# Retention layer with gated feed-forward block over 128-token tiles

A Trainium2 kernel in raw Bass, and a series of changes to it. Each change is traced through the code, then its result is given.

The kernel runs rotary retention with four heads, an output projection, a residual normalisation and a SiLU-gated feed-forward block over tiles of 128 tokens, four tiles to a sequence. Each engine walks the same slots, the first ones unrolled and the middle ones in a `Fori` loop, and one slot holds different stages of several tiles: projections of tile `s`, scores of `s - 1`, output projection of `s - 2`, down projection of `s - 6`. TensorE multiplies operands, in the projections and the feed-forward block split into high and low float32r parts, into eight PSUM banks, of which `b_rows` alternates over five stages per slot and `b_turn` is shared by the transposes. ScalarE, VectorE and gpsimd evacuate, normalise and split the results, while the sync queue loads inputs and stores outputs. Named semaphores, most of them counted per tile, order the engines, and a flag computed from the feed-forward weights chooses whether their low parts enter the products.

## The inputs

The reference program's inputs, by name, type and shape:

~~~text
L0_attn_x: float32 [8, 512, 256]
L0_attn_Wq: float32 [256, 256]
L0_attn_Wk: float32 [256, 256]
L0_attn_Wv: float32 [256, 512]
L0_attn_Wg: float32 [256, 512]
L0_attn_Wo: float32 [512, 256]
L0_attn_gn_weight: float32 [128]
L0_ffn_w_gate: int32 [768, 256]
L0_ffn_w_up: int32 [768, 256]
L0_ffn_w_down: int32 [256, 768]
~~~

## The kernel

This version passes the check below.

~~~python
from contextlib import ExitStack
import numpy as np
import concourse.bass as bass
from concourse import mybir
F32 = mybir.dt.float32
F32R = mybir.dt.float32r
I32 = mybir.dt.int32
ALU = mybir.AluOpType
ACT = mybir.ActivationFunctionType
P = 128
D = 256
KD = D // P
H = 4
DK = 64
DV = 128
V = H * DV
HID = 768
HB = HID // P
SEQ = 512
TS = SEQ // P
EPS = 1e-5
ROPE_BASE = 10000.0
SCALE = float(np.float32(1.0 / 127.0))
X1T_LAG, DOWN_LAG = 3, 6
FFN_LAG = 4
def rope_tables():
    f32 = np.float32
    inv_freq = (f32(1.0) / np.power(f32(ROPE_BASE), np.arange(0, DK, 2, dtype=f32) / f32(DK))).astype(f32)
    angle = np.outer(np.arange(SEQ, dtype=f32), inv_freq).astype(f32)
    cos, sin = np.cos(angle).astype(np.float64), np.sin(angle).astype(np.float64)
    gamma = 1.0 - np.exp2(-5.0 - np.arange(H))
    steps = np.arange(SEQ) - SEQ // 2
    decay = np.stack([gamma ** steps[:, None] * DK ** -0.5, gamma ** -steps[:, None]], 1)
    wave = np.stack([np.stack([cos, cos], 1), np.stack([-sin, sin], 1)], 1)
    full = decay[:, None, :, :, None, None] * wave[:, :, None, None]
    full = full.reshape(TS, P, 2, 2 * H * DK).transpose(1, 0, 2, 3)
    return np.ascontiguousarray(full.astype(f32))
def build_block(nc, xT, x, w_proj, w_o, gn, w_ffn, w_down, rope, out):
    tokens = x.shape[0]
    NT = tokens // P
    NSEQ = NT // TS
    LAST = NT + DOWN_LAG
    FIRST_LOOP = 2
    with ExitStack() as ctx:
        def sb(name, shape, dt=F32):
            return ctx.enter_context(nc.sbuf_tensor(name, shape, dt))
        def bank(name):
            return ctx.enter_context(nc.psum_tensor(name, [P, 512], F32))
        def sem(name):
            return ctx.enter_context(nc.semaphore(name))
        wp_hi = sb("wp_hi", [P, 3, KD, 512], F32R)
        wp_lo = sb("wp_lo", [P, 3, KD, 512], F32R)
        wo_raw = sb("wo_raw", [P, H, D])
        wo_hi = sb("wo_hi", [P, H, D], F32R)
        wo_lo = sb("wo_lo", [P, H, D], F32R)
        gn_sb = sb("gn_sb", [P, 1])
        NF = KD * 2 * HID + HB * D
        wf_int = sb("wf_int", [P, NF], I32)
        wp_raw = wf_int[:, 0:3 * KD * 512].bitcast(F32).rearrange("p (c k n) -> p c k n", c=3, k=KD)
        wf_hi = sb("wf_hi", [P, NF], F32R)
        wf_lo = sb("wf_lo", [P, NF], F32R)
        rope_sb = sb("rope_sb", [P, TS, 2, 512])
        ident = sb("ident", [P, P])
        causal = sb("causal", [P, H, P])
        ones = sb("ones", [P, P])
        eps = sb("eps", [P, H])
        half_neg = sb("half_neg", [P, H])
        wide_rows = sb("wide_rows", [P, 1])
        wide_flag = sb("wide_flag", [P, 1], I32)
        def gate_up(w, k, kind, hb):
            at = (k * 2 + kind) * HID + hb * P
            return w[:, at:at + P]
        def down_w(w, hb):
            at = KD * 2 * HID + hb * D
            return w[:, at:at + D]
        xT_raw = sb("xT_raw", [P, 2, KD, 2 * P])
        xT_hi = sb("xT_hi", [P, 2, KD, 2 * P], F32R)
        xT_lo = sb("xT_lo", [P, 2, KD, 2 * P], F32R)
        x_sb = sb("x_sb", [P, 4, D])
        rot_c = sb("rot_c", [P, 512])
        rot_s = sb("rot_s", [P, 512])
        qk = sb("qk", [P, 2, 512])
        kT = sb("kT", [P, 2, 2, P])
        qT = sb("qT", [P, 2, 2, 2, P])
        v_sb = sb("v_sb", [P, 2, V])
        g_sb = sb("g_sb", [P, 2, V])
        attn = sb("attn", [P, 2, H, P])
        state = sb("state", [P, 2, DV])
        sq = sb("sq", [P, P])
        ms = sb("ms", [P, 2, H])
        ms_eps = sb("ms_eps", [P, 2, H])
        rms = sb("rms", [P, 2, H])
        y = sb("y", [P, V])
        yT_hi = sb("yT_hi", [P, V], F32R)
        yT_lo = sb("yT_lo", [P, V], F32R)
        z1 = sb("z1", [P, D])
        st1 = sb("st1", [P, 6])
        mv1 = sb("mv1", [P, 2])
        ve1 = sb("ve1", [P, 1])
        rs1 = sb("rs1", [P, 1])
        x1 = sb("x1", [P, 4, D])
        x1_late = sb("x1_late", [P, 4, D])
        x1T_hi = sb("x1T_hi", [P, 2, KD, 2 * P], F32R)
        x1T_lo = sb("x1T_lo", [P, 2, KD, 2 * P], F32R)
        act_g = sb("act_g", [P, 2, 2 * P])
        h_full = sb("h_full", [P, 2, 2 * P])
        h_hi = sb("h_hi", [P, 2, HB, 2 * P], F32R)
        h_lo = sb("h_lo", [P, 2, HB, 2 * P], F32R)
        z2 = sb("z2", [P, D])
        st2 = sb("st2", [P, 6])
        mv2 = sb("mv2", [P, 2])
        ve2 = sb("ve2", [P, 1])
        rs2 = sb("rs2", [P, 1])
        x2 = sb("x2", [P, 2, D])
        b_rows = [bank("b_rows0"), bank("b_rows1")]
        b_turn = bank("b_turn")
        b_score = bank("b_score")
        b_o = bank("b_o")
        b_state = bank("b_state")
        b_ffn = [bank("b_ffn0"), bank("b_ffn1")]
        wp_in = [sem(f"wp_in{c}") for c in range(3)]
        wo_in, wf_in, gn_in = sem("wo_in"), sem("wf_in"), sem("gn_in")
        rope_in = [sem(f"rope_in{t}") for t in range(TS)]
        xT_in = [sem(f"xT_in{r}") for r in range(2)]
        x_in = [sem(f"x_in{r}") for r in range(2)]
        consts = sem("consts")
        wp_high, wp_split = sem("wp_high"), sem("wp_split")
        wo_scaled, wo_high, wo_split = sem("wo_scaled"), sem("wo_high"), sem("wo_split")
        filled, wf_high, wf_split = sem("filled"), sem("wf_high"), sem("wf_split")
        wide_counted, wide_summed, wide_known = sem("wide_counted"), sem("wide_summed"), sem("wide_known")
        xT_high, xT_split = sem("xT_high"), sem("xT_split")
        qk_done, v_done, g_done = sem("qk_done"), sem("v_done"), sem("g_done")
        rot_parts, rotated = sem("rot_parts"), sem("rotated")
        qkT_done, qkT_copied = sem("qkT_done"), sem("qkT_copied")
        v_copied, g_gated = sem("v_copied"), sem("g_gated")
        scores_done, masked = sem("scores_done"), sem("masked")
        o_done, state_done, state_copied = sem("o_done"), sem("state_done"), sem("state_copied")
        squared, ms_ready, rms_ready, y_ready = sem("squared"), sem("ms_ready"), sem("rms_ready"), sem("y_ready")
        yT_done, yT_high, yT_split = sem("yT_done"), sem("yT_high"), sem("yT_split")
        wo_done, z1_ready, z1_stats, z1_moments = sem("wo_done"), sem("z1_ready"), sem("z1_stats"), sem("z1_moments")
        z1_var, z1_rstd, x1_ready = sem("z1_var"), sem("z1_rstd"), sem("x1_ready")
        x1T_done, x1T_high, x1T_split = sem("x1T_done"), sem("x1T_high"), sem("x1T_split")
        x1_kept = sem("x1_kept")
        ffn_done = [sem(f"ffn_done{j}") for j in range(3)]
        silu_done = [sem(f"silu_done{j}") for j in range(3)]
        h_ready = [sem(f"h_ready{j}") for j in range(3)]
        h_high = [sem(f"h_high{j}") for j in range(3)]
        h_split = [sem(f"h_split{j}") for j in range(3)]
        down_done, z2_ready, z2_stats, z2_moments = sem("down_done"), sem("z2_ready"), sem("z2_stats"), sem("z2_moments")
        z2_var, z2_rstd, x2_ready = sem("z2_var"), sem("z2_rstd"), sem("x2_ready")
        stored = [sem(f"stored{r}") for r in range(2)]
        def exists(n, lo=0):
            return not isinstance(n, int) or lo <= n < NT
        def is_slot(s, n):
            return isinstance(s, int) and s == n
        def ffn_slot(s):
            return not isinstance(s, int) or FFN_LAG <= s < NT + FFN_LAG
        def states_to(q, t):
            return 3 * q + min(t + 1, TS - 1)
        def row_bank(t, k):
            return b_rows[(5 * t + k) % 2]
        def walk(eng, slot, first=0, loop=True):
            for s in range(first, FIRST_LOOP * TS):
                slot(s, s // TS, s % TS)
            with eng.Fori(FIRST_LOOP, NSEQ) as q:
                for t in range(TS):
                    slot(TS * q + t, q, t)
            for s in range(NT, LAST):
                slot(s, s // TS, s % TS)
        def walk_to_last(eng, slot):
            for s in range(FIRST_LOOP * TS):
                slot(s, s // TS, s % TS, s + 2 < NT)
            with eng.Fori(FIRST_LOOP, NSEQ - 1) as q:
                for t in range(TS):
                    slot(TS * q + t, q, t, True)
            for s in range(TS * (NSEQ - 1), LAST):
                slot(s, s // TS, s % TS, s + 2 < NT)
        def back(q, t, lag):
            d = t - lag
            return q + d // TS, d % TS
        block = ctx.enter_context(nc.Block())
        @block.sync
        def _(sp):
            def load_xT(pair, ring):
                sp.dma_start(xT_raw[:, ring], xT[:, :, bass.ds(pair * 2 * P, 2 * P)]).then_inc(xT_in[ring], 16)
            def load_x(pair, ring):
                rows = x[bass.ds(pair * 2 * P, 2 * P), :].rearrange("(a p) d -> p a d", p=P)
                sp.dma_start(x_sb[:, 2 * ring:2 * ring + 2, :], rows).then_inc(x_in[ring], 16)
            load_xT(0, 0)
            sp.dma_start(wp_raw[:, 0], w_proj[:, 0]).then_inc(wp_in[0], 16)
            sp.dma_start(rope_sb[:, 0], rope[:, 0]).then_inc(rope_in[0], 16)
            sp.dma_start(wp_raw[:, 1], w_proj[:, 1]).then_inc(wp_in[1], 16)
            sp.dma_start(wp_raw[:, 2], w_proj[:, 2]).then_inc(wp_in[2], 16)
            sp.dma_start(rope_sb[:, 1], rope[:, 1]).then_inc(rope_in[1], 16)
            load_xT(1, 1)
            sp.dma_start(wo_raw[:], w_o).then_inc(wo_in, 16)
            sp.dma_start(gn_sb[:], gn).then_inc(gn_in, 16)
            load_x(0, 0)
            for t in range(2, TS):
                sp.dma_start(rope_sb[:, t], rope[:, t]).then_inc(rope_in[t], 16)
            load_x(1, 1)
            sp.wait_ge(wp_split, 3)
            sp.dma_start(wf_int[:, 0:KD * 2 * HID], w_ffn).then_inc(wf_in, 16)
            sp.dma_start(wf_int[:, KD * 2 * HID:NF], w_down).then_inc(wf_in, 16)
            def slot(s, q, t):
                if t % 2 == 1:
                    ring = t // 2
                    pair = 2 * q + t // 2 + 2
                    if not isinstance(s, int) or 2 * pair < NT:
                        sp.wait_ge(xT_split, s + 1)
                        load_xT(pair, ring)
                m = s - 3
                if t % 2 == 0 and exists(m) and (not isinstance(s, int) or m + 4 < NT):
                    qm, tm = back(q, t, 3)
                    sp.wait_ge(z1_ready, m + 1)
                    load_x(2 * qm + tm // 2 + 2, tm // 2)
                n = s - DOWN_LAG
                if exists(n):
                    qn, tn = back(q, t, DOWN_LAG)
                    sp.wait_ge(x2_ready, n + 1)
                    sp.dma_start(out[bass.ds(n * P, P), :], x2[:, tn % 2, :]).then_inc(stored[tn % 2], 16)
            for s in range(0, FIRST_LOOP * TS):
                slot(s, s // TS, s % TS)
            with sp.Fori(FIRST_LOOP, NSEQ - 1) as q:
                for t in range(TS):
                    slot(TS * q + t, q, t)
            for s in range(TS * (NSEQ - 1), LAST):
                slot(s, s // TS, s % TS)
            for r in range(2):
                sp.wait_ge(stored[r], 16 * (NT // 2))
        @block.tensor
        def _(pe):
            def wait_bank(s, k, stages):
                n, banks = len(stages), 2 if len(stages) == len(row_stages) else 1
                for d in range(banks, 6 * n, banks):
                    back_slots, stage = divmod(k - d, n)
                    lag, read = stages[stage]
                    m = s + back_slots - lag
                    if exists(m):
                        pe.wait_ge(read, m + 1)
                        return
            row_stages = [(0, rot_parts), (0, v_copied), (0, g_gated), (2, z1_ready), (DOWN_LAG, z2_ready)]
            turn_stages = [(1, qkT_copied), (X1T_LAG, x1T_split), (2, yT_split)]
            def split_product(dst, stat, mov):
                n = len(stat)
                for i in range(n):
                    (sh, sl), (mh, ml) = stat[i], mov[i]
                    passes = [(sh, mh), (sh, ml), (sl, mh)]
                    passes = [p for p in passes if p[0] is not None and p[1] is not None]
                    for j, (a, b) in enumerate(passes):
                        mm = pe.matmul(dst, a, b, start=(i == 0 and j == 0),
                                       stop=(i == n - 1 and j == len(passes) - 1))
                return mm
            def slot(s, q, t, wide):
                now = exists(s)
                n1 = s - 1
                q1, t1 = back(q, t, 1)
                if exists(n1):
                    pe.wait_ge(rotated, n1 + 1)
                    wait_bank(s, 0, turn_stages)
                    for b in range(4):
                        mm = pe.transpose(b_turn[:, b * P:(b + 1) * P], qk[:, t1 % 2, b * P:(b + 1) * P], ident[:])
                    mm.then_inc(qkT_done, 1)
                def project(c, done):
                    ring, at = (t // 2) % 2, (t % 2) * P
                    stat = [(xT_hi[:, ring, k, at:at + P], xT_lo[:, ring, k, at:at + P]) for k in range(KD)]
                    mov = [(wp_hi[:, c, k, :], wp_lo[:, c, k, :]) for k in range(KD)]
                    split_product(row_bank(t, c)[:], stat, mov).then_inc(done, 1)
                if now:
                    pe.wait_ge(xT_split, s + 1)
                    if is_slot(s, 0):
                        pe.wait_ge(wp_split, 1)
                    wait_bank(s, 0, row_stages)
                    project(0, qk_done)
                if exists(n1):
                    pe.wait_ge(qkT_copied, n1 + 1)
                    if exists(n1 - 1):
                        pe.wait_ge(masked, n1)
                    for pr in range(2):
                        mm = pe.matmul(b_score[:, pr * 2 * P:(pr + 1) * 2 * P], kT[:, t1 % 2, pr, :],
                                       qT[:, t1 % 2, pr].rearrange("p a b -> p (a b)"), start=True, stop=True)
                    mm.then_inc(scores_done, 1)
                n3 = s - X1T_LAG
                if exists(n3):
                    q3, t3 = back(q, t, 3)
                    pe.wait_ge(x1_ready, n3 + 1)
                    wait_bank(s, 1, turn_stages)
                    for k in range(KD):
                        mm = pe.transpose(b_turn[:, k * P:(k + 1) * P], x1[:, (t - 3) % 4, k * P:(k + 1) * P], ident[:])
                    mm.then_inc(x1T_done, 1)
                if now:
                    if is_slot(s, 0):
                        pe.wait_ge(wp_split, 2)
                    wait_bank(s, 1, row_stages)
                    project(1, v_done)
                if exists(n1):
                    pe.wait_ge(masked, n1 + 1)
                    pe.wait_ge(v_copied, n1 + 1)
                    if exists(n1 - 1):
                        pe.wait_ge(y_ready, n1)
                    if t1 > 0:
                        pe.wait_ge(state_copied, states_to(q1, t1 - 1))
                    for h in range(H):
                        dst = b_o[:, h * DV:(h + 1) * DV]
                        if t1 > 0:
                            pe.matmul(dst, qT[:, t1 % 2, h // 2, h % 2, :], state[:, h // 2, :], start=True, stop=False)
                        mm = pe.matmul(dst, attn[:, t1 % 2, h, :], v_sb[:, t1 % 2, h * DV:(h + 1) * DV],
                                       start=(t1 == 0), stop=True)
                    mm.then_inc(o_done, 1)
                    if t1 < TS - 1:
                        if t1 == 0 and exists(n1 - 2):
                            pe.wait_ge(state_copied, states_to(q1, t1) - 1)
                        for pr in range(2):
                            mm = pe.matmul(b_state[:, pr * 256:(pr + 1) * 256],
                                           qk[:, t1 % 2, 256 + pr * P:256 + (pr + 1) * P],
                                           v_sb[:, t1 % 2, pr * 256:(pr + 1) * 256],
                                           start=(t1 == 0 and pr == 0), stop=(t1 == TS - 2),
                                           skip_group_check=True)
                        mm.then_inc(state_done, 1)
                n2 = s - 2
                q2, t2 = back(q, t, 2)
                if exists(n2):
                    pe.wait_ge(y_ready, n2 + 1)
                    wait_bank(s, 2, turn_stages)
                    for h in range(H):
                        mm = pe.transpose(b_turn[:, h * P:(h + 1) * P], y[:, h * P:(h + 1) * P], ident[:])
                    mm.then_inc(yT_done, 1)
                if now:
                    if is_slot(s, 0):
                        pe.wait_ge(wp_split, 3)
                    wait_bank(s, 2, row_stages)
                    project(2, g_done)
                def gate_up_block(j):
                    hb = 3 * (t % 2) + j
                    ring = ((t - FFN_LAG) // 2) % 2
                    dst = b_ffn[(3 * t + j) % 2]
                    f = s - FFN_LAG
                    if j == 2:
                        pe.wait_ge(h_ready[0], f + 1)
                    elif exists(f - 1):
                        pe.wait_ge(h_ready[j + 1], f)
                    mov = [(x1T_hi[:, ring, k, :], x1T_lo[:, ring, k, :]) for k in range(KD)]
                    for kind in range(2):
                        stat = [(gate_up(wf_hi, k, kind, hb), gate_up(wf_lo, k, kind, hb) if wide else None)
                                for k in range(KD)]
                        mm = split_product(dst[:, kind * 256:(kind + 1) * 256], stat, mov)
                    mm.then_inc(ffn_done[j], 1)
                if ffn_slot(s):
                    pe.wait_ge(x1T_split, s - 2 if t % 2 == 0 else s - 3)
                    gate_up_block(0)
                if exists(n2):
                    pe.wait_ge(yT_split, n2 + 1)
                    if is_slot(s, 2):
                        pe.wait_ge(wo_split, 1)
                    wait_bank(s, 3, row_stages)
                    stat = [(yT_hi[:, h * P:(h + 1) * P], yT_lo[:, h * P:(h + 1) * P]) for h in range(H)]
                    mov = [(wo_hi[:, h, :], wo_lo[:, h, :]) for h in range(H)]
                    split_product(row_bank(t, 3)[:, 0:D], stat, mov).then_inc(wo_done, 1)
                if ffn_slot(s):
                    gate_up_block(1)
                n6 = s - DOWN_LAG
                if exists(n6):
                    ring, at = ((t - DOWN_LAG) // 2) % 2, (t % 2) * P
                    for j in range(3):
                        pe.wait_ge(h_split[j], s - FFN_LAG if t % 2 == 0 else s - FFN_LAG - 1)
                    wait_bank(s, 4, row_stages)
                    stat = [(h_hi[:, ring, hb, at:at + P], h_lo[:, ring, hb, at:at + P]) for hb in range(HB)]
                    mov = [(down_w(wf_hi, hb), down_w(wf_lo, hb) if wide else None) for hb in range(HB)]
                    split_product(row_bank(t, 4)[:, 0:D], stat, mov).then_inc(down_done, 1)
                if ffn_slot(s):
                    gate_up_block(2)
            pe.wait_ge(consts, 1)
            for s in range(FFN_LAG):
                slot(s, s // TS, s % TS, False)
            pe.wait_ge(wide_counted, 1)
            pe.wait_ge(wf_split, 1)
            pe.matmul(b_ffn[0][:, 0:1], ones[:], wide_rows[:], start=True, stop=True).then_inc(wide_summed, 1)
            pe.wait_ge(wide_known, 1)
            wide = pe.value_load(wide_flag[0:1, 0:1])
            with pe.If(wide != 0):
                walk(pe, lambda s, q, t: slot(s, q, t, True), FFN_LAG)
            with pe.Else():
                walk(pe, lambda s, q, t: slot(s, q, t, False), FFN_LAG)
        @block.scalar
        def _(act):
            def xT_high_part(s, q, t):
                ring, at = t // 2, (t % 2) * P
                act.wait_ge(xT_in[ring], 16 * (q + 1))
                if exists(s - 4):
                    act.wait_ge(g_done, s - 3)
                act.copy(xT_hi[:, ring, :, at:at + P], xT_raw[:, ring, :, at:at + P]).then_inc(xT_high, 1)
            xT_high_part(0, 0, 0)
            xT_high_part(1, 0, 1)
            for c in range(3):
                act.wait_ge(wp_in[c], 16)
                act.copy(wp_hi[:, c], wp_raw[:, c]).then_inc(wp_high, 1)
            def slot(s, q, t, ahead):
                n1, n2, n3 = s - 1, s - 2, s - 3
                q1, t1 = back(q, t, 1)
                if is_slot(s, 2):
                    act.wait_ge(wf_in, 32)
                    act.copy(wf_hi[:], wf_int[:]).then_inc(wf_high, 1)
                if exists(n1):
                    act.wait_ge(qkT_done, n1 + 1)
                    if is_slot(s, 1):
                        act.wait_ge(consts, 1)
                    if exists(n1 - 2):
                        act.wait_ge(o_done, n1 - 1)
                    half = DK
                    src = b_turn[:].rearrange("p (b n) -> p b n", b=4)
                    act.copy(kT[:, t1 % 2], src[:, 2:4, :])
                    for a in range(2):
                        rows = slice(a * half, (a + 1) * half)
                        last = act.copy(qT[rows, t1 % 2, :, a, :], src[rows, 0:2, :])
                    last.then_inc(qkT_copied, 1)
                if exists(n3):
                    ring, at = ((t - 3) // 2) % 2, ((t - 3) % 2) * P
                    act.wait_ge(x1T_done, n3 + 1)
                    if exists(n3 - 4):
                        act.wait_ge(ffn_done[2], n3 - 2 if (t - 3) % 2 == 0 else n3 - 3)
                    act.copy(x1T_hi[:, ring, :, at:at + P],
                             b_turn[:, 0:KD * P].rearrange("p (k n) -> p k n", k=KD)).then_inc(x1T_high, 1)
                if ahead:
                    xT_high_part(s + 2, *back(q, t, -2))
                n4 = s - 4
                if exists(n4):
                    t4 = back(q, t, 4)[1]
                    act.wait_ge(x1_ready, n4 + 1)
                    if exists(n4 - 4):
                        act.wait_ge(z2_ready, n4 - 3)
                    act.copy(x1_late[:, t4, :], x1[:, t4, :]).then_inc(x1_kept, 1)
                if exists(s):
                    act.wait_ge(v_done, s + 1)
                    if exists(n2):
                        act.wait_ge(o_done, n2 + 1)
                        q2, t2 = back(q, t, 2)
                        act.wait_ge(state_done, states_to(q2, t2))
                    act.copy(v_sb[:, t % 2], row_bank(t, 1)[:]).then_inc(v_copied, 1)
                if exists(n1):
                    act.wait_ge(o_done, n1 + 1)
                    if exists(n1 - 2):
                        act.wait_ge(ms_ready, n1 - 1)
                    for h in range(H):
                        if h > 0 or exists(n1 - 1):
                            act.wait_ge(squared, 4 * n1 + h)
                        act.activation(sq[:], b_o[:, h * DV:(h + 1) * DV], ACT.Square, scale=float(DV) ** -0.5,
                                       accum_out=ms[:, t1 % 2, h:h + 1]).then_inc(squared, 1)
                if exists(n1) and t1 < TS - 1:
                    act.wait_ge(state_done, states_to(q1, t1))
                    for a in range(2):
                        rows = slice(a * DK, (a + 1) * DK)
                        last = act.copy(state[rows], b_state[rows].rearrange("p (c n) -> p c n", c=2)[
                            :, :, a * DV:(a + 1) * DV])
                    last.then_inc(state_copied, 1)
                if exists(n2):
                    act.wait_ge(yT_done, n2 + 1)
                    if exists(n3):
                        act.wait_ge(wo_done, n3 + 1)
                    act.copy(yT_hi[:], b_turn[:]).then_inc(yT_high, 1)
                if exists(s):
                    act.wait_ge(g_done, s + 1)
                    if exists(n2):
                        act.wait_ge(y_ready, n2 + 1)
                    act.activation(g_sb[:, t % 2], row_bank(t, 2)[:], ACT.Silu).then_inc(g_gated, 1)
                if ffn_slot(s):
                    f = s - FFN_LAG
                    ring = ((t - FFN_LAG) // 2) % 2
                    for j in range(3):
                        hb, u = 3 * (t % 2) + j, (3 * t + j) % 2
                        act.wait_ge(ffn_done[j], f + 1)
                        if j == 2:
                            act.wait_ge(h_ready[0], f + 1)
                        elif exists(f - 1):
                            act.wait_ge(h_ready[j + 1], f)
                        act.activation(act_g[:, u], b_ffn[u][:, 0:256], ACT.Silu, scale=SCALE).then_inc(silu_done[j], 1)
                        act.wait_ge(h_ready[j], f + 1)
                        if exists(f - 4):
                            act.wait_ge(down_done, f - 2 if t % 2 == 0 else f - 3)
                        act.copy(h_hi[:, ring, hb], h_full[:, u]).then_inc(h_high[j], 1)
            walk_to_last(act, slot)
        @block.vector
        def _(dve):
            for c in range(3):
                dve.wait_ge(wp_high, c + 1)
                dve.tensor_tensor(wp_lo[:, c], wp_raw[:, c], wp_hi[:, c].bitcast(F32), ALU.subtract).then_inc(wp_split, 1)
            def prepare_wo():
                dve.wait_ge(wo_in, 16)
                dve.wait_ge(gn_in, 16)
                dve.tensor_scalar(wo_raw[:], wo_raw[:], gn_sb[:, 0:1], None, ALU.mult).then_inc(wo_scaled, 1)
                dve.wait_ge(wo_scaled, 1)
                dve.tensor_copy(wo_hi[:], wo_raw[:]).then_inc(wo_high, 1)
                dve.wait_ge(wo_high, 1)
                dve.tensor_tensor(wo_lo[:], wo_raw[:], wo_hi[:].bitcast(F32), ALU.subtract).then_inc(wo_split, 1)
            def count_wide():
                dve.wait_ge(wf_high, 1)
                dve.tensor_tensor(wf_lo[:], wf_int[:], wf_hi[:].bitcast(F32), ALU.subtract).then_inc(wf_split, 1)
                dve.wait_ge(wf_split, 1)
                dve.tensor_scalar(wf_int[:].bitcast(F32), wf_lo[:].bitcast(F32), 0.0, None, ALU.not_equal, ALU.add,
                                  accum_out=wide_rows[:]).then_inc(wide_counted, 1)
            def slot(s, q, t):
                n1, n2, n3, n6 = s - 1, s - 2, s - 3, s - DOWN_LAG
                q1, t1 = back(q, t, 1)
                if is_slot(s, 1):
                    prepare_wo()
                if is_slot(s, 3):
                    count_wide()
                if is_slot(s, 4):
                    dve.wait_ge(wide_summed, 1)
                    dve.tensor_copy(wide_flag[:], b_ffn[0][:, 0:1]).then_inc(wide_known, 1)
                if exists(s):
                    dve.wait_ge(qk_done, s + 1)
                    if isinstance(s, int) and s < TS:
                        dve.wait_ge(rope_in[s], 16)
                    if exists(n1):
                        dve.wait_ge(rotated, n1 + 1)
                    src = row_bank(t, 0)[:]
                    halves = lambda ap: ap.rearrange("p (c e f) -> p c e f", e=2, f=DK // 2)
                    dve.tensor_tensor(rot_c[:], src, rope_sb[:, t, 0, :], ALU.mult)
                    for e in range(2):
                        last = dve.tensor_tensor(halves(rot_s[:])[:, :, e], halves(src)[:, :, 1 - e],
                                                 halves(rope_sb[:, t, 1, :])[:, :, e], ALU.mult)
                    last.then_inc(rot_parts, 1)
                if exists(n1):
                    dve.wait_ge(scores_done, n1 + 1)
                    if is_slot(s, 1):
                        dve.wait_ge(consts, 1)
                    if exists(n1 - 2):
                        dve.wait_ge(o_done, n1 - 1)
                    dve.tensor_tensor(attn[:, t1 % 2].rearrange("p a b -> p (a b)"), b_score[:],
                                      causal[:].rearrange("p a b -> p (a b)"), ALU.mult).then_inc(masked, 1)
                if exists(s):
                    dve.wait_ge(rot_parts, s + 1)
                    if exists(n2):
                        q2, t2 = back(q, t, 2)
                        dve.wait_ge(qkT_done, n2 + 1)
                        dve.wait_ge(state_done, states_to(q2, t2))
                    dve.tensor_tensor(qk[:, t % 2], rot_c[:], rot_s[:], ALU.add).then_inc(rotated, 1)
                if exists(n3):
                    ring, at = ((t - 3) // 2) % 2, ((t - 3) % 2) * P
                    dve.wait_ge(x1T_high, n3 + 1)
                    dve.tensor_tensor(x1T_lo[:, ring, :, at:at + P],
                                      b_turn[:, 0:KD * P].rearrange("p (k n) -> p k n", k=KD),
                                      x1T_hi[:, ring, :, at:at + P].bitcast(F32), ALU.subtract).then_inc(x1T_split, 1)
                if exists(n2):
                    dve.wait_ge(yT_high, n2 + 1)
                    dve.tensor_tensor(yT_lo[:], b_turn[:], yT_hi[:].bitcast(F32), ALU.subtract).then_inc(yT_split, 1)
                if exists(n1):
                    dve.wait_ge(rms_ready, n1 + 1)
                    dve.wait_ge(g_gated, n1 + 1)
                    if exists(n1 - 1):
                        dve.wait_ge(yT_done, n1)
                    for h in range(H):
                        cols = slice(h * DV, (h + 1) * DV)
                        last = dve.scalar_tensor_tensor(y[:, cols], b_o[:, cols], rms[:, t1 % 2, h:h + 1],
                                                        g_sb[:, t1 % 2, cols], ALU.mult, ALU.mult)
                    last.then_inc(y_ready, 1)
                def hidden(j, stats=None, n=None):
                    if stats is not None and exists(n):
                        dve.wait_ge(stats, n + 1)
                    if not ffn_slot(s):
                        return
                    u = (3 * t + j) % 2
                    f = s - FFN_LAG
                    dve.wait_ge(silu_done[j], f + 1)
                    if j == 2:
                        dve.wait_ge(h_split[0], f + 1)
                    elif exists(f - 1):
                        dve.wait_ge(h_split[j + 1], f)
                    dve.tensor_tensor(h_full[:, u], b_ffn[u][:, 256:512], act_g[:, u], ALU.mult).then_inc(h_ready[j], 1)
                hidden(0)
                if exists(n2):
                    q2, t2 = back(q, t, 2)
                    dve.wait_ge(wo_done, n2 + 1)
                    dve.wait_ge(x_in[t2 // 2], 16 * (q2 + 1))
                    if exists(n3):
                        dve.wait_ge(x1_ready, n3 + 1)
                    dve.tensor_tensor(z1[:], row_bank(t, 3)[:, 0:D], x_sb[:, t2, :], ALU.add).then_inc(z1_ready, 1)
                    dve.wait_ge(z1_ready, n2 + 1)
                    dve.bn_stats(st1[:], z1[:]).then_inc(z1_stats, 1)
                hidden(1, z1_stats, n2)
                if exists(n2):
                    dve.bn_aggr(mv1[:], st1[:]).then_inc(z1_moments, 1)
                    dve.wait_ge(z1_rstd, n2 + 1)
                    if exists(n2 - 4):
                        dve.wait_ge(x1_kept, n2 - 3)
                        dve.wait_ge(x1T_done, n2 - 3)
                    dve.tensor_scalar(x1[:, t2, :], z1[:], mv1[:, 0:1], rs1[:, 0:1], ALU.subtract,
                                      ALU.mult).then_inc(x1_ready, 1)
                if exists(n6):
                    q6, t6 = back(q, t, DOWN_LAG)
                    dve.wait_ge(down_done, n6 + 1)
                    dve.wait_ge(x1_kept, n6 + 1)
                    if exists(n6 - 1):
                        dve.wait_ge(x2_ready, n6)
                    dve.scalar_tensor_tensor(z2[:], row_bank(t, 4)[:, 0:D], SCALE * SCALE, x1_late[:, t6, :],
                                             ALU.mult, ALU.add).then_inc(z2_ready, 1)
                    dve.wait_ge(z2_ready, n6 + 1)
                    dve.bn_stats(st2[:], z2[:]).then_inc(z2_stats, 1)
                hidden(2, z2_stats, n6)
                if exists(n6):
                    dve.bn_aggr(mv2[:], st2[:]).then_inc(z2_moments, 1)
                    dve.wait_ge(z2_rstd, n6 + 1)
                    if exists(n6 - 2):
                        dve.wait_ge(stored[t6 % 2], 16 * (2 * q6 + t6 // 2))
                    dve.tensor_scalar(x2[:, t6 % 2, :], z2[:], mv2[:, 0:1], rs2[:, 0:1], ALU.subtract,
                                      ALU.mult).then_inc(x2_ready, 1)
            walk(dve, slot)
        @block.gpsimd
        def _(pool):
            pool.memset(ident[:], 0.0)
            pool.memset(ones[:], 1.0)
            pool.memset(causal[:], 1.0)
            pool.memset(qT[:], 0.0)
            pool.memset(eps[:], EPS)
            pool.memset(half_neg[:], -0.5).then_inc(filled, 1)
            pool.wait_ge(filled, 1)
            pool.affine_select(out=ident[:], in_=ident[:], compare_op=ALU.not_equal, fill=1.0, base=0,
                               pattern=[[-1, P]], channel_multiplier=1)
            pool.affine_select(out=causal[:], in_=causal[:], compare_op=ALU.is_ge, fill=0.0, base=0,
                               pattern=[[0, H], [1, P]], channel_multiplier=-1).then_inc(consts, 1)
            def split_xT(s, q, t):
                ring, at = t // 2, (t % 2) * P
                pool.wait_ge(xT_high, s + 1)
                pool.tensor_tensor(xT_lo[:, ring, :, at:at + P], xT_raw[:, ring, :, at:at + P],
                                   xT_hi[:, ring, :, at:at + P].bitcast(F32), ALU.subtract).then_inc(xT_split, 1)
            split_xT(0, 0, 0)
            split_xT(1, 0, 1)
            def slot(s, q, t, ahead):
                n1, n2, n6 = s - 1, s - 2, s - DOWN_LAG
                q1, t1 = back(q, t, 1)
                if ahead:
                    split_xT(s + 2, *back(q, t, -2))
                if exists(n1):
                    pool.wait_ge(squared, 4 * n1 + 4)
                    if exists(n1 - 2):
                        pool.wait_ge(y_ready, n1 - 1)
                    pool.tensor_tensor(ms_eps[:, t1 % 2], ms[:, t1 % 2], eps[:], ALU.add).then_inc(ms_ready, 1)
                    pool.wait_ge(ms_ready, n1 + 1)
                    pool.tensor_tensor(rms[:, t1 % 2], ms_eps[:, t1 % 2], half_neg[:], ALU.pow).then_inc(rms_ready, 1)
                def low(j):
                    u, hb = (3 * t + j) % 2, 3 * (t % 2) + j
                    ring = ((t - FFN_LAG) // 2) % 2
                    pool.wait_ge(h_high[j], s - FFN_LAG + 1)
                    pool.tensor_tensor(h_lo[:, ring, hb], h_full[:, u], h_hi[:, ring, hb].bitcast(F32),
                                       ALU.subtract).then_inc(h_split[j], 1)
                def inv_std(n, moments, var, rstd, mv, ve, rs):
                    pool.wait_ge(moments, n + 1)
                    pool.tensor_tensor(ve[:], mv[:, 1:2], eps[:, 0:1], ALU.add).then_inc(var, 1)
                    pool.wait_ge(var, n + 1)
                    pool.tensor_tensor(rs[:], ve[:], half_neg[:, 0:1], ALU.pow).then_inc(rstd, 1)
                if ffn_slot(s):
                    low(0)
                if ffn_slot(s):
                    low(1)
                if exists(n2):
                    inv_std(n2, z1_moments, z1_var, z1_rstd, mv1, ve1, rs1)
                if ffn_slot(s):
                    low(2)
                if exists(n6):
                    inv_std(n6, z2_moments, z2_var, z2_rstd, mv2, ve2, rs2)
            walk_to_last(pool, slot)
def kernel(L0_attn_x, L0_attn_Wq, L0_attn_Wk, L0_attn_Wv, L0_attn_Wg, L0_attn_Wo, L0_attn_gn_weight,
           L0_ffn_w_gate, L0_ffn_w_up, L0_ffn_w_down):
    import concourse.bacc as bacc
    from concourse.bass_utils import run_bass_kernel_spmd
    def laid(a):
        return np.ascontiguousarray(np.asarray(a))
    x = laid(L0_attn_x).reshape(-1, D)
    rows = lambda w: w.reshape(-1, P, w.shape[1]).transpose(1, 0, 2)
    proj = np.concatenate([np.asarray(w) for w in (L0_attn_Wq, L0_attn_Wk, L0_attn_Wv, L0_attn_Wg)], 1)
    gate_up = np.concatenate([np.asarray(L0_ffn_w_gate).T, np.asarray(L0_ffn_w_up).T], 1)
    arrays = {
        "in_xT": laid(rows(x.T)),
        "in_x": x,
        "in_w_proj": laid(rows(proj).reshape(P, KD, 3, 512).transpose(0, 2, 1, 3)),
        "in_w_o": laid(rows(np.asarray(L0_attn_Wo))),
        "in_gn": laid(L0_attn_gn_weight).reshape(P, 1),
        "in_w_ffn": laid(rows(gate_up).reshape(P, KD * 2 * HID)),
        "in_w_down": laid(rows(np.asarray(L0_ffn_w_down).T).reshape(P, HB * D)),
        "in_rope": rope_tables(),
    }
    nc = bacc.Bacc("TRN2", target_bir_lowering=False, num_devices=1)
    args = [nc.dram_tensor(n, a.shape, mybir.dt.from_np(a.dtype), kind="ExternalInput").ap()
            for n, a in arrays.items()]
    out = nc.dram_tensor("out_0", x.shape, F32, kind="ExternalOutput").ap()
    build_block(nc, *args, out)
    result = run_bass_kernel_spmd(nc, [arrays], core_ids=[0])
    return result.results[0]["out_0"].reshape(np.asarray(L0_attn_x).shape)
~~~

## The check

Each version is built for the chip and then run in the instruction-level simulator with its race detector on. The run must end, and the outputs must be finite and agree with the reference within bounds. A version can fail by a data race (a PSUM bank conflict among them), a semaphore race, a deadlock, NaN or inf, wrong values, a read of memory that it has not written, or a refusal by the build. The simulator fills memory that was never written with NaN and refuses most reads of bytes that still belong to an earlier tile.

## Change 1, to the kernel above

~~~diff
--- before.py
+++ after.py
@@ -328,7 +328,7 @@
                 if now:
                     if is_slot(s, 0):
                         pe.wait_ge(wp_split, 3)
-                    wait_bank(s, 2, row_stages)
+                    pe.wait_ge(rot_parts, s + 1)
                     project(2, g_done)
                 def gate_up_block(j):
                     hb = 3 * (t % 2) + j
@@ -352,7 +352,8 @@
                     pe.wait_ge(yT_split, n2 + 1)
                     if is_slot(s, 2):
                         pe.wait_ge(wo_split, 1)
-                    wait_bank(s, 3, row_stages)
+                    if now:
+                        pe.wait_ge(v_copied, s + 1)
                     stat = [(yT_hi[:, h * P:(h + 1) * P], yT_lo[:, h * P:(h + 1) * P]) for h in range(H)]
                     mov = [(wo_hi[:, h, :], wo_lo[:, h, :]) for h in range(H)]
                     split_product(row_bank(t, 3)[:, 0:D], stat, mov).then_inc(wo_done, 1)
~~~

In the tensor queue, the `wait_bank` before `project(2, g_done)` becomes a wait on `rot_parts`, and the one before the `wo_done` product becomes a wait on `v_copied` issued only when `now`. Two things are to be checked: whether `rot_parts` at `s + 1` covers the last read of `row_bank(t, 2)`, and whether the `wo_done` product follows the last read of `row_bank(t, 3)` in slots past `NT`.

`row_bank(t, k)` is `b_rows[(5 * t + k) % 2]`, so `project(2, g_done)` reuses the bank of the same slot's `project(0, qk_done)`. Three vector multiplies read that bank, and `last.then_inc(rot_parts, 1)` sits on the third. VectorE's queue is strict FIFO by the Trainium skill's PSUM page, and one increment falls per slot, so `rot_parts` at `s + 1` follows all three reads. They wait for `qk_done`, which the tensor queue raised earlier in the slot.

While `now`, the bank of the `wo_done` product was last filled by `project(1, v_done)`, whose only reader raises `v_copied` to `s + 1`. In slots `NT` and `NT + 1` that projection is absent, and the previous tenant is slot `s - 1`'s `down_done` product. Its reader raises `z2_ready`, and the vector queue itself passes `dve.wait_ge(z2_ready, n6 + 1)` in slot `s - 1`. Only in slot `s` does it issue the `yT_lo` subtraction that lifts `yT_split` to `n2 + 1`, the value the tensor queue awaits just before the product. Both banks are free when written.

Verdict: it passes the check.

Result: the version passed the check.

## Change 2, to the kernel above

This one passes the check and is taken as given; a later change starts from it.

~~~diff
--- before.py
+++ after.py
@@ -126,7 +126,7 @@
         consts = sem("consts")
         wp_high, wp_split = sem("wp_high"), sem("wp_split")
         wo_scaled, wo_high, wo_split = sem("wo_scaled"), sem("wo_high"), sem("wo_split")
-        filled, wf_high, wf_split = sem("filled"), sem("wf_high"), sem("wf_split")
+        wf_cast, wf_high, wf_split = sem("wf_cast"), sem("wf_high"), sem("wf_split")
         wide_counted, wide_summed, wide_known = sem("wide_counted"), sem("wide_summed"), sem("wide_known")
         xT_high, xT_split = sem("xT_high"), sem("xT_split")
         qk_done, v_done, g_done = sem("qk_done"), sem("v_done"), sem("g_done")
@@ -328,7 +328,7 @@
                 if now:
                     if is_slot(s, 0):
                         pe.wait_ge(wp_split, 3)
-                    wait_bank(s, 2, row_stages)
+                    pe.wait_ge(rot_parts, s + 1)
                     project(2, g_done)
                 def gate_up_block(j):
                     hb = 3 * (t % 2) + j
@@ -397,9 +397,6 @@
             def slot(s, q, t, ahead):
                 n1, n2, n3 = s - 1, s - 2, s - 3
                 q1, t1 = back(q, t, 1)
-                if is_slot(s, 2):
-                    act.wait_ge(wf_in, 32)
-                    act.copy(wf_hi[:], wf_int[:]).then_inc(wf_high, 1)
                 if exists(n1):
                     act.wait_ge(qkT_done, n1 + 1)
                     if is_slot(s, 1):
@@ -492,21 +489,18 @@
                 dve.wait_ge(wo_high, 1)
                 dve.tensor_tensor(wo_lo[:], wo_raw[:], wo_hi[:].bitcast(F32), ALU.subtract).then_inc(wo_split, 1)
             def count_wide():
-                dve.wait_ge(wf_high, 1)
-                dve.tensor_tensor(wf_lo[:], wf_int[:], wf_hi[:].bitcast(F32), ALU.subtract).then_inc(wf_split, 1)
                 dve.wait_ge(wf_split, 1)
                 dve.tensor_scalar(wf_int[:].bitcast(F32), wf_lo[:].bitcast(F32), 0.0, None, ALU.not_equal, ALU.add,
                                   accum_out=wide_rows[:]).then_inc(wide_counted, 1)
+                dve.wait_ge(wide_summed, 1)
+                dve.tensor_copy(wide_flag[:], b_ffn[0][:, 0:1]).then_inc(wide_known, 1)
             def slot(s, q, t):
                 n1, n2, n3, n6 = s - 1, s - 2, s - 3, s - DOWN_LAG
                 q1, t1 = back(q, t, 1)
                 if is_slot(s, 1):
                     prepare_wo()
-                if is_slot(s, 3):
+                if is_slot(s, 4):
                     count_wide()
-                if is_slot(s, 4):
-                    dve.wait_ge(wide_summed, 1)
-                    dve.tensor_copy(wide_flag[:], b_ffn[0][:, 0:1]).then_inc(wide_known, 1)
                 if exists(s):
                     dve.wait_ge(qk_done, s + 1)
                     if isinstance(s, int) and s < TS:
@@ -612,8 +606,8 @@
             pool.memset(causal[:], 1.0)
             pool.memset(qT[:], 0.0)
             pool.memset(eps[:], EPS)
-            pool.memset(half_neg[:], -0.5).then_inc(filled, 1)
-            pool.wait_ge(filled, 1)
+            pool.memset(half_neg[:], -0.5).then_inc(wf_cast, 1)
+            pool.wait_ge(wf_cast, 1)
             pool.affine_select(out=ident[:], in_=ident[:], compare_op=ALU.not_equal, fill=1.0, base=0,
                                pattern=[[-1, P]], channel_multiplier=1)
             pool.affine_select(out=causal[:], in_=causal[:], compare_op=ALU.is_ge, fill=0.0, base=0,
@@ -625,6 +619,15 @@
                                    xT_hi[:, ring, :, at:at + P].bitcast(F32), ALU.subtract).then_inc(xT_split, 1)
             split_xT(0, 0, 0)
             split_xT(1, 0, 1)
+            def prepare_ffn():
+                pool.wait_ge(wf_in, 32)
+                for i, n in enumerate(range(0, NF, 512)):
+                    pool.tensor_copy(wf_int[:, n:n + 512].bitcast(F32), wf_int[:, n:n + 512]).then_inc(wf_cast, 1)
+                pool.wait_ge(wf_cast, 1 + NF // 512)
+                pool.tensor_scalar(wf_hi[:], wf_int[:].bitcast(F32), 1.0, None, ALU.mult).then_inc(wf_high, 1)
+                pool.wait_ge(wf_high, 1)
+                pool.tensor_tensor(wf_lo[:], wf_int[:].bitcast(F32), wf_hi[:].bitcast(F32),
+                                   ALU.subtract).then_inc(wf_split, 1)
             def slot(s, q, t, ahead):
                 n1, n2, n6 = s - 1, s - 2, s - DOWN_LAG
                 q1, t1 = back(q, t, 1)
@@ -658,6 +661,8 @@
                     low(2)
                 if exists(n6):
                     inv_std(n6, z2_moments, z2_var, z2_rstd, mv2, ve2, rs2)
+                if is_slot(s, 1):
+                    prepare_ffn()
             walk_to_last(pool, slot)
 def kernel(L0_attn_x, L0_attn_Wq, L0_attn_Wk, L0_attn_Wv, L0_attn_Wg, L0_attn_Wo, L0_attn_gn_weight,
            L0_ffn_w_gate, L0_ffn_w_up, L0_ffn_w_down):
~~~

## Change 3, to the kernel above

~~~diff
--- before.py
+++ after.py
@@ -270,7 +270,8 @@
                     pe.wait_ge(xT_split, s + 1)
                     if is_slot(s, 0):
                         pe.wait_ge(wp_split, 1)
-                    wait_bank(s, 0, row_stages)
+                    if exists(s - 3):
+                        pe.wait_ge(z1_ready, s - 2)
                     project(0, qk_done)
                 if exists(n1):
                     pe.wait_ge(qkT_copied, n1 + 1)
@@ -284,7 +285,8 @@
                 if exists(n3):
                     q3, t3 = back(q, t, 3)
                     pe.wait_ge(x1_ready, n3 + 1)
-                    wait_bank(s, 1, turn_stages)
+                    if not exists(n1) and exists(n3 + 1):
+                        pe.wait_ge(yT_split, n3 + 1)
                     for k in range(KD):
                         mm = pe.transpose(b_turn[:, k * P:(k + 1) * P], x1[:, (t - 3) % 4, k * P:(k + 1) * P], ident[:])
                     mm.then_inc(x1T_done, 1)
~~~

Two `wait_bank` calls are replaced: `project(0, qk_done)` waits on `z1_ready` once `s - 3` exists, and the `x1` transpose waits on `yT_split` only where `n1` does not exist and `n3 + 1` does. Two things are to be checked: whether `project(0, qk_done)` follows the last read of its bank in slots 1 and 2, and whether every `x1` transpose follows the last read of `b_turn`.

`row_bank(1, 0)` is `b_rows[1]`, the bank that slot 0's `project(1, v_done)` filled. Its reader is the scalar copy into `v_sb`, which raises `v_copied` to 1. In slot 1 `s - 3` is -2, so the new condition issues no wait. By then the tensor queue has awaited `wp_split` 3, `rot_parts` 1, `rotated` 1 and `xT_split` 2; on ScalarE these rest on `xT_high` 2 and `wp_high` 3, issued before scalar slot 0. `v_copied` at 1 is first awaited after slot 1's `project(1, v_done)`. The slot 1 write of `b_rows[1]` can thus meet ScalarE's read, and the Trainium skill's PSUM page says such accesses to one bank and quadrant collide without arbitration. Slot 2 is open in the same way against `v_copied` 2 on `b_rows[0]`, but comes later in the queue.

For `b_turn`, while `n1` exists the score products already wait for `qkT_copied` at `n1 + 1`. In slots `NT + 1` and `NT + 2` the last tenant is the previous slot's `y` transpose, whose `yT_split` that slot's `wo_done` product awaited. That place holds; slot 1 races.

Verdict: it fails with a data race.

Result: the version failed with a data race.

~~~text
PsumBankConflict: PSUM bank conflict (core 0): PE WRITE(b_rows1) and the earlier Activation READ(b_rows1) both use PSUM bank 1, partitions 0-31, and nothing orders them: the earlier instruction is Activation instruction #7 and engine PE is only synchronized with Activation instructions through #5. Two engines may not access one 2048-byte PSUM bank within the same 32-partition quadrant at the same time, reads included and whether or not their bytes overlap (here partitions 0-127 on Activation and 0-127 on PE): the bank is one single-ported RAM per partition and the hardware does not arbitrate. On trn2 the NEFF runs to completion and NRT reports TRAINIUM_NC_ERROR_TYPE_PSUM_COLLISION (NRT_EXEC_COMPLETED_WITH_ERR, code 1004), a colliding read can return corrupted data and a colliding Activation or DVE write is mostly dropped; measured for every pairing of a PE write, an Activation read or write and a DVE read or write in one block, clean across quadrants and across banks. Order the two with a semaphore wait, or put them on different banks. (neuron-cc's scheduler fences such pairs, in a pass concourse does not run; Tile serializes the accesses to each PSUM bank.)
[cut]
~~~

## Change 4, on top of change 2

This one passes the check and is taken as given; later changes start from it.

~~~diff
--- before.py
+++ after.py
@@ -328,7 +328,7 @@
                 if now:
                     if is_slot(s, 0):
                         pe.wait_ge(wp_split, 3)
-                    pe.wait_ge(rot_parts, s + 1)
+                    wait_bank(s, 2, row_stages)
                     project(2, g_done)
                 def gate_up_block(j):
                     hb = 3 * (t % 2) + j
~~~

## Change 5, on top of change 4

~~~diff
--- before.py
+++ after.py
@@ -489,6 +489,8 @@
                 dve.wait_ge(wo_high, 1)
                 dve.tensor_tensor(wo_lo[:], wo_raw[:], wo_hi[:].bitcast(F32), ALU.subtract).then_inc(wo_split, 1)
             def count_wide():
+                dve.wait_ge(wf_high, 1)
+                dve.tensor_tensor(wf_lo[:], wf_int[:], wf_hi[:].bitcast(F32), ALU.subtract).then_inc(wf_split, 1)
                 dve.wait_ge(wf_split, 1)
                 dve.tensor_scalar(wf_int[:].bitcast(F32), wf_lo[:].bitcast(F32), 0.0, None, ALU.not_equal, ALU.add,
                                   accum_out=wide_rows[:]).then_inc(wide_counted, 1)
~~~

`count_wide` in the vector queue now waits on `wf_high`, recomputes `wf_lo` from `wf_int` and `wf_hi`, and increments `wf_split`, while gpsimd's `prepare_ffn` keeps its own subtraction and increment. Two things are to be checked: whether `wf_int`, read as `I32`, holds integers when the vector queue subtracts, and whether the two writes of `wf_lo` are ordered with each other and with readers behind `wf_split` at 1.

gpsimd's `prepare_ffn` rewrites `wf_int` through `.bitcast(F32)` in nine copies before it raises `wf_high`. The new subtraction waits for `wf_high` at 1 and reads `wf_int[:]` as `I32`, so it meets float bit patterns: a weight of 1 reads as 1065353216. The low parts it writes are wrong, which is one fault, but they reach a product only after `wide_known`.

Two instructions now raise `wf_split`. gpsimd issues its subtraction at the end of slot 1, ahead of the slot 2 `rms_ready` increment that the vector queue awaits before slot 4. GpSimd's queue is strict FIFO, so the two writes of `wf_lo` are ordered, and `wf_split` is already 1 when `count_wide` begins.

`dve.wait_ge(wf_split, 1)` therefore passes on gpsimd's increment, while the vector increment would be the second. The `tensor_scalar` behind it reads `wf_lo` with nothing placing it after the vector write just issued. The Trainium skill's VectorE page says the drain does not make a same-engine read after write safe. This race lies inside `count_wide`, so it is met before the wrong values enter a product.

Verdict: it fails with a data race.

Result: the version failed with a data race.

~~~text
RaceCondition: Single-core race (core 0)
READ(wf_lo) without proper synchronization with prior op WRITE(wf_lo) which is DVE instruction #49, but this READ is only synchronized with DVE instructions through #47.
Prior Instruction I-4048 : DVE TensorTensor wait:S[wf_high]>=1 out=[dt.float32r@wf_lo_set:[[4608, 128], [1, 4608]]] in=[dt.int32@wf_int_set:[[4608, 128], [1, 4608]], dt.float32@wf_hi_set:[[4608, 128], [1, 4608]]] op=AluOpType.subtract  update:S[wf_split]++1
[cut]
~~~
